# A change to a kernel

A Trainium2 kernel in raw Bass. Each change is traced through the code before it is run; then its result is given, and at the end why.

## The inputs

From the reference program:

~~~python
kernel_name = 'mk_xattn_seq_d1_seqx_r2_56a0f2'
~~~

The reference program's inputs, by name, type and shape:

~~~text
x: float32 [16, 256, 512]
ctx_1024: float32 [16, 256, 512]
L0_xattn_Wk: float32 [512, 512]
L0_xattn_bk: float32 [512]
L0_xattn_Wv: float32 [512, 512]
L0_xattn_bv: float32 [512]
L0_xattn_Wo: float32 [512, 512]
L0_xattn_bo: float32 [512]
L0_xattn_gammas: float32 [16, 1, 1]
L0_xattn_ln1_w: float32 [512]
L0_xattn_ln1_b: float32 [512]
L0_xattn_W1: float32 [2048, 512]
L0_xattn_b1: float32 [2048]
L0_xattn_W2: float32 [512, 2048]
L0_xattn_b2: float32 [512]
L0_xattn_ln2_w: float32 [512]
L0_xattn_ln2_b: float32 [512]
~~~

## The kernel

This version passes the check below. Parts that the changes do not touch are left out, as marked.

~~~python
from contextlib import ExitStack
import concourse.bass as bass
from concourse import mybir
F32 = mybir.dt.float32
F32R = mybir.dt.float32r
I32 = mybir.dt.int32
ALU = mybir.AluOpType
ACT = mybir.ActivationFunctionType
P = 128
NEG = -1e32
EPS_LN = 1e-5
TE_MIN = 1e-5
R_TINY = 1e-30
def build(nc, x_rows, x_t, ctx_t, wk, bk, wv, bv, wo, bo, gammas, ln1_w, ln1_b,
          w1, b1, w2, b2, ln2_w, ln2_b, out):
    B, S, D = x_rows.shape
    H = gammas.shape[0]
    F = b1.shape[1] * P
    DK = D // H
    KT = D // P
    RT = S // P
    NQ = D // P
    HQ = P // DK
    FT = F // P
    SCALE = 1.0 / float(DK) ** 0.5
    assert RT == 2 and HQ == 4 and NQ == 4 and S == 256 and FT == 16 and B % 2 == 0 and B >= 8
    R = P // HQ
    NB = S // R
    WIDTH = [R * (b + 1) for b in range(NB)]
    ORDER = [b for n in range(NB // 2) for b in (NB // 2 + n, NB // 2 - 1 - n)]
    W_AT = {b: sum(WIDTH[a] + 1 for a in ORDER[:n]) for n, b in enumerate(ORDER)}
    QW = sum(WIDTH) + NB
    PAIR = QW // (NB // 2)
    SLOT = {b: b - NB // 2 if b >= NB // 2 else NB - 1 - b for b in range(NB)}
    S_GROUPS = ((7, 2, 0), (6, 4), (5, 3, 1))
    NS = len(S_GROUPS)
    P_AT = {b: P * b if b < NB // 2 else P * (NB // 2) + S * (b - NB // 2) for b in range(NB)}
    PW = P_AT[NB - 1] + S
# ... lines 39 to 43 left out
    with ExitStack() as whole:
        def sem(name):
            return whole.enter_context(nc.semaphore(name))
        def tensor(name, shape, dt=F32, stack=whole):
            return stack.enter_context(nc.sbuf_tensor(name, shape, dt))
        bank = [whole.enter_context(nc.psum_tensor(f"bank{i}", [P, 512], F32)) for i in range(8)]
        s_bank, pt_bank, av_bank, pj_bank, h_bank, y_bank = bank[0:2], bank[2], bank[3], bank[4], bank[5], bank[6:8]
        with ExitStack() as loaded:
            wk_raw, wv_raw, wo_raw = (tensor(n, [P, KT, D], F32, loaded) for n in ("wk_raw", "wv_raw", "wo_raw"))
            x_raw, c_raw = (tensor(n, [P, KT, S], F32, loaded) for n in ("x_raw", "c_raw"))
            ring_raw = tensor("ring_raw", [P, 8, 2, 512], F32, loaded)
        wk_lo, wv_lo, wo_lo = (tensor(n, [P, KT, D], F32R) for n in ("wk_lo", "wv_lo", "wo_lo"))
        x_lo, c_lo = (tensor(n, [P, KT, S], F32R) for n in ("x_lo", "c_lo"))
        w_ring = tensor("w_ring", [P, 8, 2, 512], F32R)
        ident = tensor("ident", [P, P])
        tiny = tensor("tiny", [P, 1])
        eps = tensor("eps", [P, 1])
# ... lines 61 to 68 stand in the diff
        s_sb = tensor("s_sb", [P, 2, QW])
        w_sb = tensor("w_sb", [P, 2, QW])
# ... lines 71 to 77 stand in the diff
        u_sb = tensor("u_sb", [P, RT, D])
        rows = tensor("rows", [P, 2, RT, D])
        xt_hi, xt_lo = (tensor(n, [P, KT, S], F32R) for n in ("xt_hi", "xt_lo"))
        h_sb = tensor("h_sb", [P, 2, S])
        h_hi, h_lo = (tensor(n, [P, 2, 2, S], F32R) for n in ("h_hi", "h_lo"))
        bo_bc, l1w_bc, l1b_bc, l2w_bc, l2b_bc = (
            tensor(n, [P, D]) for n in ("bo_bc", "l1w_bc", "l1b_bc", "l2w_bc", "l2b_bc"))
        bk_col, bv_col, b2_col, nb2_col = (tensor(n, [P, KT]) for n in ("bk_col", "bv_col", "b2_col", "nb2_col"))
        b1_col = tensor("b1_col", [P, FT])
        g_in = tensor("g_in", [P, NQ])
        gamma2 = tensor("gamma2", [P, NQ])
        m1, nm1, zi, gz, m2, nm2, z2 = (tensor(n, [P, NQ, NB]) for n in ("m1", "nm1", "zi", "gz", "m2", "nm2", "z2"))
# ... lines 90 to 92 left out
        iota_i = cc_sb[:, 0].bitcast(I32)
        g_tmp = cc_sb[:, 1, 0:8 * NQ].rearrange("p (n c) -> p n c", n=8)
# ... lines 95 to 122 left out
        r_ok = sem("r_ok")
        log_ok = sem("log_ok")
        root_ok = sem("root_ok")
        te_ok = sem("te_ok")
        clip_ok = sem("clip_ok")
        s2_ok = sem("s2_ok")
        nm2_ok = sem("nm2_ok")
        p_ok = sem("p_ok")
        pt_mm = sem("pt_mm")
# ... lines 132 to 140 stand in the diff
        u_ok = sem("u_ok")
        bn1_ok = sem("bn1_ok")
        mv1_ok = sem("mv1_ok")
        ve1_ok = sem("ve1_ok")
        rstd1_ok = sem("rstd1_ok")
        scaled1_ok = sem("scaled1_ok")
        x1_ok = sem("x1_ok")
        raw_in = [sem(f"raw_in{n}") for n in range(4)]
        ffw_hi_ok = sem("ffw_hi_ok")
# ... lines 150 to 180 left out
        def _(sp):
# ... lines 182 to 225 left out
            with nc.allow_non_contiguous_dma(reason="short vectors, once"):
                for h in range(HQ):
                    sp.dma_start(g_in[R * h:R * h + R, :],
                                 gammas.rearrange("(c h) -> h c", h=HQ)[h].partition_broadcast(R)).then_inc(col_in, 16)
                raw_weight(1, wv_raw, wv)
                sp.dma_start(bv_col[:], bv.rearrange("(k p) -> p k", p=P)).then_inc(col_in, 16)
# ... lines 232 to 240 left out
            def step(i, now, last, ffn, done, ahead):
                for c in range(NQ):
                    if c == 0 and ffn:
# ... lines 244 to 247 left out
                    if c == 1:
                        if ffn:
# ... lines 250 to 253 left out
                        if ffn:
                            w1_behind(i - 2, 5)
                            w2_behind(i - 2, 4)
                    if c == 2:
                        if ffn:
# ... lines 259 to 265 left out
                        if ffn:
                            w1_behind(i - 2, 7)
                            w2_behind(i - 2, 6)
                    if c == 3:
                        if ffn:
# ... lines 271 to 291 left out
        def _(pe):
            def queries_keys(i, c):
                cols = slice(P * c, P * c + P)
                for n, (hi, lo) in enumerate(((x_hi, x_lo), (c_hi, c_lo))):
                    if c == 0:
                        pe.wait_ge(xc_lo_ok, 2 * i + n + 1)
                    for k in range(KT):
                        mm = three_passes(pj_bank[:, n * S:(n + 1) * S], wk_hi[:, k, cols], wk_lo[:, k, cols],
                                          hi[:, k], lo[:, k], k == 0, k == KT - 1)
                mm.then_inc(qk_mm, 1)
            def values(i, t):
                if i == 0 and t == 0:
                    pe.wait_ge(w_lo_ok, 1)
                at = slice(P * t, P * t + P)
                for k in range(KT):
                    mm = three_passes(pj_bank[:], c_hi[:, k, at], c_lo[:, k, at], wv_hi[:, k], wv_lo[:, k],
                                      k == 0, k == KT - 1)
                mm.then_inc(v_mm, 1)
            def project_rows(i, t):
                if t == 0:
                    pe.wait_ge(w_lo_ok, 2)
                    pe.wait_ge(cc_lo_ok, NQ * i + NQ)
                at = slice(P * t, P * t + P)
                for k in range(KT):
                    mm = three_passes(pj_bank[:], cc_hi[:, k, at], cc_lo[:, k, at], wo_hi[:, k], wo_lo[:, k],
                                      k == 0, k == KT - 1)
                mm.then_inc(wo_mm, 1)
            def scores(i, c, g):
                if g == 0:
                    pe.wait_ge(qk_ok, NQ * i + c + 1)
                n = NS * c + g
                if n >= 2 or i > 0:
                    pe.wait_ge(s_ok, NS * NQ * i + n - 1)
                at = 0
                for b in S_GROUPS[g]:
                    for h in range(HQ):
                        on = slice(DK * h, DK * h + DK)
                        mm = nc.tensor.matmul(s_bank[n % 2][on, at:at + WIDTH[b]],
                                              qk_sb[on, c % 2, 0, R * b:R * b + R],
                                              qk_sb[on, c % 2, 1, S - WIDTH[b]:S], start=True, stop=True,
                                              skip_group_check=True)
# ... lines 333 to 339 stand in the diff
                    at = (P_AT[m], P_AT[m + NB // 2] + P, P_AT[m + NB // 2])[n]
                    mm = nc.tensor.transpose(pt_bank[:, P * m:P * m + P], p_sb[:, at:at + P], ident[:])
                mm.then_inc(pt_mm, 1)
            def attend(i, c):
# ... lines 344 to 354 stand in the diff
                    for h in range(HQ):
                        feat = DK * (HQ * c + h)
# ... lines 357 to 366 stand in the diff
                if half == 0:
                    pe.wait_ge(x1_ok, RT * i + RT)
                    if i > 0:
                        pe.wait_ge(h_ok, NP * i)
                else:
                    pe.wait_ge(xt_hi_ok, KT * i + 2)
                    pe.wait_ge(xt_lo_ok, KT * i + 2)
                for k in (0, 1):
                    for t in range(RT):
                        mm = nc.tensor.transpose(h_bank[:, S * k + P * t:S * k + P * t + P],
                                                 rows[:, i % 2, t, P * (2 * half + k):P * (2 * half + k) + P], ident[:])
                mm.then_inc(xt_mm, 1)
            def hidden(i, p):
                g = NP * i + p
                if p == 0:
                    pe.wait_ge(xt_hi_ok, KT * i + KT)
                    pe.wait_ge(xt_lo_ok, KT * i + KT)
                else:
                    pe.wait_ge(h_ok, g)
                pe.wait_ge(w1_in[p % 2], 16 * ((NP // 2) * i + p // 2 + 1))
                for r in range(2):
                    for k in range(KT):
                        hi, lo = (w_ring[:, 2 * (p % 2) + r, part, P * k:P * k + P] for part in range(2))
                        mm = three_passes(h_bank[:, S * r:S * r + S], hi, lo, xt_hi[:, k], xt_lo[:, k],
                                          k == 0, k == KT - 1)
                mm.then_inc(h_mm, 1)
            def add_hidden(i, p):
                g = NP * i + p
                pe.wait_ge(h_lo_ok, g + 1)
                pe.wait_ge(w2_in[p % 2], 16 * ((NP // 2) * i + p // 2 + 1))
                for r in range(2):
                    f = 2 * p + r
                    for t in range(RT):
                        if f == 0 and i > 0:
                            pe.wait_ge(y_ok, RT * (i - 1) + t + 1)
                        at = slice(P * t, P * t + P)
                        hi, lo = (w_ring[:, 4 + 2 * (p % 2) + r, part] for part in range(2))
                        mm = three_passes(y_bank[t][:], h_hi[:, p % 2, r, at], h_lo[:, p % 2, r, at], hi, lo,
                                          f == 0, f == FT - 1)
                mm.then_inc(y_step, 1)
# ... lines 407 to 418 stand in the diff
                    pe.wait_ge(qk_ok, 1)
                    values(0, 0)
# ... lines 421 to 435 stand in the diff
                if ffn:
# ... lines 437 to 460 stand in the diff
                if last:
                    pe.wait_ge(qk_ok, min(NQ * i + 3, NQ * B))
# ... lines 463 to 482 stand in the diff
                        pe.wait_ge(qk_ok, NQ * i + 3)
                    queries_keys(i, 3)
                if ffn:
                    hidden(i - 2, 7)
                if now:
                    attend(i, 0)
                if last:
# ... lines 490 to 516 stand in the diff
                    pe.wait_ge(qk_ok, NQ * i + 5)
                    values(i + 1, 0)
                if last:
                    add_hidden(i - 1, 0)
            pe.wait_ge(wk_lo_ok, 1)
            queries_keys(0, 0)
            pe.wait_ge(const_ok, CONSTS)
            over_batches(step)
        @block.scalar
        def _(act):
            nc.scalar.preload_act_table_set("natural_log_exp_and_others")
            def weight_high(n, hi, raw):
                act.wait_ge(wraw_in[n], 16)
                nc.scalar.copy(hi[:], raw[:]).then_inc(w_hi_ok, 1)
            def qk_copy(i, c):
# ... lines 532 to 536 left out
                nc.scalar.activation(qk_sb[:, c % 2], pj_bank[:].rearrange("p (n s) -> p n s", n=2),
                                     ACT.Identity, bias=bk_col[:, c:c + 1]).then_inc(qk_ok, 1)
            def value_rows(i, t):
                act.wait_ge(v_mm, RT * i + t + 1)
                if t == 0 and i >= 2:
                    act.wait_ge(av_mm, NQ * (i - 2) + NQ)
                nc.scalar.copy(v_sb[:, i % 2, t], pj_bank[:]).then_inc(v_ok, 1)
            def first_exp(i, c):
                act.wait_ge(nm1_ok, NQ * i + c + 1)
                if NQ * i + c >= 2:
                    act.wait_ge(p_ok, HQ * (NQ * i + c - 1))
                for b in ORDER:
                    at = slice(W_AT[b], W_AT[b] + WIDTH[b] + 1)
                    e = nc.scalar.activation(w_sb[:, c % 2, at], s_sb[:, c % 2, at], ACT.Exp, scale=SCALE,
                                             bias=nm1[:, c, b:b + 1])
                e.then_inc(e1_ok, 1)
            def effect(i, c):
                act.wait_ge(r_ok, NQ * i + c + 1)
                nc.scalar.activation(w_sb[:, c % 2], w_sb[:, c % 2], ACT.Ln, bias=tiny[:]).then_inc(log_ok, 1)
                act.wait_ge(log_ok, NQ * i + c + 1)
                nc.scalar.activation(w_sb[:, c % 2], w_sb[:, c % 2], ACT.Exp, scale=0.5).then_inc(root_ok, 1)
                act.wait_ge(root_ok, NQ * i + c + 1)
                nc.scalar.activation(w_sb[:, c % 2], w_sb[:, c % 2], ACT.Exp, scale=-1.0).then_inc(te_ok, 1)
            def second_exp(i, c, half):
                if half == 0:
                    act.wait_ge(nm2_ok, NQ * i + c + 1)
                if c >= 1 or i > 0:
                    act.wait_ge(pt_mm, 12 * i + 3 * (c - 1) + (1 if half == 0 else 3))
                for b in range(NB // 2 * half, NB // 2 * half + NB // 2):
                    at = P_AT[b] + (P if b < NB // 2 else S) - WIDTH[b]
                    e = nc.scalar.activation(p_sb[:, at:at + WIDTH[b]],
                                             w_sb[:, c % 2, W_AT[b]:W_AT[b] + WIDTH[b]], ACT.Exp, scale=SCALE,
                                             bias=nm2[:, c, b:b + 1], accum_out=z2[:, c, b:b + 1])
                    if b % 2 == 1:
                        e.then_inc(p_ok, 1)
            def turned(i, c, n):
                act.wait_ge(pt_mm, 12 * i + 3 * c + n + 1)
# ... lines 574 to 589 stand in the diff
                if i > 0:
                    act.wait_ge(x1_ok, RT * i)
                nc.scalar.activation(rstd1[:], mv1[:, :, 1], ACT.Ln, bias=eps[:]).then_inc(ve1_ok, 1)
                act.wait_ge(ve1_ok, i + 1)
                nc.scalar.activation(rstd1[:], rstd1[:], ACT.Exp, scale=-0.5).then_inc(rstd1_ok, 1)
            def deviation2(i):
                act.wait_ge(mv2_ok, RT * i + RT)
                if i > 0:
                    act.wait_ge(out_ok, RT * i)
                nc.scalar.activation(rstd2[:], mv2[:, :, 1], ACT.Ln, bias=eps[:]).then_inc(ve2_ok, 1)
                act.wait_ge(ve2_ok, i + 1)
                nc.scalar.activation(rstd2[:], rstd2[:], ACT.Exp, scale=-0.5).then_inc(rstd2_ok, 1)
            def rows_high(i, half):
# ... lines 603 to 607 left out
                for k in (2 * half, 2 * half + 1):
                    nc.scalar.activation(xt_hi[:, k], h_bank[:, S * (k % 2):S * (k % 2) + S], ACT.Identity,
                                         bias=nb2_col[:, k:k + 1]).then_inc(xt_hi_ok, 1)
            def relu(i, p):
# ... lines 612 to 617 left out
                for r in range(2):
                    e = nc.scalar.activation(h_sb[:, r], h_bank[:, S * r:S * r + S], ACT.Relu,
                                             bias=b1_col[:, 2 * p + r:2 * p + r + 1])
                e.then_inc(h_ok, 1)
            def hidden_high(i, p):
# ... lines 623 to 625 left out
                    act.wait_ge(y_step, g - 1)
                nc.scalar.copy(h_hi[:, p % 2], h_sb[:]).then_inc(h_hi_ok, 1)
            def split_high(f):
                n = f % 4
                act.wait_ge(raw_in[n], 32 * (f // 4 + 1))
                nc.scalar.copy(w_ring[:, 2 * n:2 * n + 2, 0],
                               ring_raw[:, 2 * n:2 * n + 2, 1]).then_inc(ffw_hi_ok, 1)
            def features(i, p):
                relu(i, p)
# ... lines 635 to 647 stand in the diff
                    value_rows(0, 0)
# ... lines 649 to 684 stand in the diff
                if now:
                    second_exp(i, 0, 1)
# ... lines 687 to 737 stand in the diff
                    split_high(f)
            weight_high(0, wk_hi, wk_raw)
            act.wait_ge(gam_dve, 1)
            nc.scalar.activation(g_tmp[:, 1], g_tmp[:, 0], ACT.Exp).then_inc(gam_act, 1)
            weight_high(1, wv_hi, wv_raw)
            act.wait_ge(col_in, 16 * COLS)
            qk_copy(0, 0)
            weight_high(2, wo_hi, wo_raw)
            act.wait_ge(const_ok, CONSTS)
            over_batches(step)
        @block.vector
        def _(dve):
# ... lines 750 to 761 left out
            def then(ins):
                chain[0] += 1
                ins.then_inc(gam_dve, 1)
                dve.wait_ge(gam_dve, chain[0])
            minus_abs, y, two_y, inv, z, zz, acc, sp = (g_tmp[:, n] for n in range(8))
            then(nc.vector.scalar_tensor_tensor(minus_abs, g_in[:], -1.0, g_in[:], ALU.mult, ALU.min))
            dve.wait_ge(gam_act, 1)
            then(nc.vector.tensor_scalar(two_y, y, 2.0, None, ALU.add))
            then(nc.vector.reciprocal(inv, two_y))
            then(nc.vector.tensor_tensor(z, y, inv, ALU.mult))
            then(nc.vector.tensor_tensor(zz, z, z, ALU.mult))
            then(nc.vector.tensor_scalar(acc, zz, 1.0 / 15, None, ALU.mult))
            for n in range(13, 1, -2):
                then(nc.vector.scalar_tensor_tensor(acc, acc, 1.0 / n, zz, ALU.add, ALU.mult))
            then(nc.vector.scalar_tensor_tensor(acc, acc, 1.0, z, ALU.add, ALU.mult))
            then(nc.vector.tensor_scalar(acc, acc, 2.0, None, ALU.mult))
            then(nc.vector.scalar_tensor_tensor(sp, g_in[:], 0.0, acc, ALU.max, ALU.add))
            then(nc.vector.tensor_tensor(gamma2[:], sp, sp, ALU.mult))
            weight_low(1, wv_lo, wv_hi, wv_raw).then_inc(w_lo_ok, 1)
            dve.wait_ge(const_ok, CONSTS)
# ... lines 782 to 786 left out
            def mask_scores(i, c, g):
                n = NS * c + g
                dve.wait_ge(s_mm, NS * NQ * i + n + 1)
                at = 0
                for b in S_GROUPS[g]:
                    m = nc.vector.tensor_tensor_reduce(
                        out=s_sb[:, c % 2, W_AT[b] + 1:W_AT[b] + 1 + WIDTH[b]], in0=s_bank[n % 2][:, at:at + WIDTH[b]],
                        in1=mask[:, 0:WIDTH[b]], scale=1.0, scalar=NEG, op0=ALU.add, op1=ALU.max,
                        accum_out=m1[:, c, b:b + 1])
                    at += WIDTH[b]
                m.then_inc(s_ok, 1)
                if g == NS - 1:
                    dve.wait_ge(s_ok, NS * (NQ * i + c + 1))
                    nc.vector.tensor_scalar(nm1[:, c], m1[:, c], -SCALE, None, ALU.mult).then_inc(nm1_ok, 1)
            def running_sums(i, c):
                dve.wait_ge(e1_ok, NQ * i + c + 1)
                nc.vector.tensor_tensor_scan(w_sb[:, c % 2], carry[:], w_sb[:, c % 2], 0.0,
                                             ALU.mult, ALU.add).then_inc(scan_ok, 1)
                dve.wait_ge(scan_ok, NQ * i + c + 1)
                top = WIDTH[NB // 2]
                nc.vector.reciprocal(zi[:, c, 0:NB // 2], w_sb[:, c % 2, top:QW:PAIR + R])
                nc.vector.reciprocal(zi[:, c, NB // 2:NB], w_sb[:, c % 2, PAIR - 1:QW:PAIR]).then_inc(zi_ok, 1)
                dve.wait_ge(zi_ok, NQ * i + c + 1)
                nc.vector.tensor_scalar(gz[:, c], zi[:, c], gamma2[:, c:c + 1], None, ALU.mult).then_inc(gz_ok, 1)
                dve.wait_ge(gz_ok, NQ * i + c + 1)
                for b in ORDER:
                    w = w_sb[:, c % 2, W_AT[b]:W_AT[b] + WIDTH[b]]
                    r = nc.vector.scalar_tensor_tensor(w, w, gz[:, c, SLOT[b]:SLOT[b] + 1], dist[:, 0:WIDTH[b]],
                                                       ALU.mult, ALU.mult)
                r.then_inc(r_ok, 1)
            def decayed_scores(i, c):
                dve.wait_ge(te_ok, NQ * i + c + 1)
                nc.vector.tensor_scalar(w_sb[:, c % 2], w_sb[:, c % 2], TE_MIN, None, ALU.max).then_inc(clip_ok, 1)
                dve.wait_ge(clip_ok, NQ * i + c + 1)
                for b in ORDER:
                    w = w_sb[:, c % 2, W_AT[b]:W_AT[b] + WIDTH[b]]
                    r = nc.vector.tensor_tensor_reduce(
                        out=w, in0=w, in1=s_sb[:, c % 2, W_AT[b] + 1:W_AT[b] + 1 + WIDTH[b]], scale=1.0, scalar=NEG,
                        op0=ALU.mult, op1=ALU.max, accum_out=m2[:, c, b:b + 1])
# ... lines 826 to 845 stand in the diff
                dve.wait_ge(wo_mm, RT * i + t + 1)
                nc.vector.tensor_tensor(u_sb[:, t], pj_bank[:], u_sb[:, t], ALU.add).then_inc(u_ok, 1)
            def moments1(i):
                for t in range(RT):
                    dve.wait_ge(u_ok, RT * i + t + 1)
                    nc.vector.bn_stats(bn1[:, t], u_sb[:, t]).then_inc(bn1_ok, 1)
                for t in range(RT):
                    dve.wait_ge(bn1_ok, RT * i + t + 1)
                    nc.vector.bn_aggr(mv1[:, t], bn1[:, t]).then_inc(mv1_ok, 1)
            def weigh1(i):
                for t in range(RT):
                    dve.wait_ge(mv1_ok, RT * i + t + 1)
                    nc.vector.scalar_tensor_tensor(u_sb[:, t], u_sb[:, t], mv1[:, t, 0:1], l1w_bc[:],
                                                   ALU.subtract, ALU.mult).then_inc(scaled1_ok, 1)
            def shift1(i):
# ... lines 861 to 865 left out
                for t in range(RT):
                    dve.wait_ge(scaled1_ok, RT * i + t + 1)
                    nc.vector.scalar_tensor_tensor(rows[:, i % 2, t], u_sb[:, t], rstd1[:, t:t + 1], l1b_bc[:],
                                                   ALU.mult, ALU.add).then_inc(x1_ok, 1)
            def rows_low(i, half):
                dve.wait_ge(xt_hi_ok, KT * i + 2 * half + 2)
                for k in (2 * half, 2 * half + 1):
                    nc.vector.scalar_tensor_tensor(xt_lo[:, k], h_bank[:, S * (k % 2):S * (k % 2) + S],
                                                   nb2_col[:, k:k + 1], xt_hi[:, k].bitcast(F32),
                                                   ALU.add, ALU.subtract).then_inc(xt_lo_ok, 1)
            def hidden_low(i, p):
                dve.wait_ge(h_hi_ok, NP * i + p + 1)
                nc.vector.tensor_tensor(h_lo[:, p % 2], h_sb[:], h_hi[:, p % 2].bitcast(F32),
                                        ALU.subtract).then_inc(h_lo_ok, 1)
# ... lines 880 to 889 left out
                    nc.vector.bn_aggr(mv2[:, t], bn2[:, t]).then_inc(mv2_ok, 1)
            def finish_rows(i):
                for t in range(RT):
                    dve.wait_ge(mv2_ok, RT * i + t + 1)
                    nc.vector.scalar_tensor_tensor(rows[:, i % 2, t], rows[:, i % 2, t], mv2[:, t, 0:1], l2w_bc[:],
                                                   ALU.subtract, ALU.mult).then_inc(scaled2_ok, 1)
                dve.wait_ge(rstd2_ok, i + 1)
                for t in range(RT):
                    dve.wait_ge(scaled2_ok, RT * i + t + 1)
# ... lines 899 to 960 stand in the diff
                    residual(i - 1, 1)
                    moments1(i - 1)
                if now:
                    mask_scores(i, 2, 2)
                if last:
                    weigh1(i - 1)
# ... lines 967 to 989 stand in the diff
                if ffn:
                    add_rows(i - 2)
                if now:
                    running_sums(i, 3)
# ... lines 994 to 1001 stand in the diff
        @block.gpsimd
        def _(pool):
            made = [0]
            def then(ins):
                made[0] += 1
                ins.then_inc(const_ok, 1)
                pool.wait_ge(const_ok, made[0])
            def inputs_high(i):
                pool.wait_ge(xraw_in, 16 * i + 16)
                nc.gpsimd.tensor_copy(x_hi[:], x_raw[:]).then_inc(xc_hi_ok, 1)
                pool.wait_ge(craw_in, 16 * i + 16)
# ... lines 1013 to 1019 stand in the diff
            for b in range(NB):
                then(nc.gpsimd.memset(carry[:, W_AT[b]:W_AT[b] + 1], 0.0))
                then(nc.gpsimd.memset(s_sb[:, :, W_AT[b]:W_AT[b] + 1], NEG))
            then(nc.gpsimd.tensor_copy(dist[:], iota_i))
            for h in range(HQ):
# ... lines 1025 to 1033 stand in the diff
            pool.wait_ge(col_in, 16 * COLS)
            nc.gpsimd.tensor_scalar(nb2_col[:], b2_col[:], -1.0, None, ALU.mult).then_inc(const_ok, 1)
            pool.wait_ge(cons_in, 16 * 6)
            pool.wait_ge(const_ok, CONSTS + 1)
            nc.gpsimd.tensor_tensor(l1b_bc[:], l1b_bc[:], b2_bc, ALU.add).then_inc(col_ok, 1)
            def add_bias(i):
                pool.wait_ge(xrow_in, 16 * i + 16)
                nc.gpsimd.tensor_tensor(u_sb[:], u_sb[:], bo_bc[:].unsqueeze(1).broadcast_to([P, RT, D]),
                                        ALU.add).then_inc(xb_ok, 1)
            def step(i, now, last, ffn, done, ahead):
                if i == 0:
                    add_bias(0)
                if ahead:
                    inputs_high(i + 1)
# ... lines 1048 to 1054 stand in the diff
    import concourse.bacc as bacc
    from concourse.bass_utils import run_bass_kernel_spmd
    a = {k.removeprefix("L0_xattn_"): np.asarray(v) for k, v in inputs.items()}
    x, ctx = a["x"], a["ctx_1024"]
    B, S, D = x.shape
    F = a["b1"].shape[0]
    kt, ft = D // P, F // P
    def features_first(t):
        return t.reshape(B, S, kt, P).transpose(0, 3, 2, 1)
# ... lines 1064 to 1077 left out
    out = nc.dram_tensor("out", (B, S, D), F32, kind="ExternalOutput").ap()
# ... lines 1079 to 1081 left out
~~~

## The check

Each version is built for the chip and then run in the instruction-level simulator with its race detector on. The run must end, and the outputs must be finite and agree with the reference within bounds. A version can fail by a data race, a semaphore race, a deadlock, NaN or inf, wrong values, a read of memory that it has not written, or a refusal by the build. The simulator fills memory that was never written with NaN and refuses most reads of bytes that still belong to an earlier tile. The race detector takes semaphore waits and drains, with what follows from them, as order. Queue order serves between TensorE's matmuls and transposes, except in the row-tile case below; on another engine it does not order a compute instruction's write after an earlier compute instruction's read, whatever the distance. It also counts as data races, when nothing orders them, two engines on one PSUM bank and 32-partition quadrant, reads included; two matmuls from different row tiles of one tiling mode into one bank and quadrant; and two Pool instructions in which different Q7 cores both read or both write the same 16 partitions, the cores being counted from each operand's start partition. A wait on an engine's compute instruction covers its earlier compute instructions. Most reads of SBUF or PSUM bytes last written under another tensor's name are refused, padding included.

## Change 1, to the kernel above

~~~diff
--- before.py
+++ after.py
@@ -61,8 +61,6 @@
         mask = tensor("mask", [P, S])
         dist = tensor("dist", [P, S])
         carry = tensor("carry", [P, QW])
-        head_ones = tensor("head_ones", [P, P])
-        delta = tensor("delta", [P, R])
         wk_hi, wv_hi, wo_hi = (tensor(n, [P, KT, D], F32R) for n in ("wk_hi", "wv_hi", "wo_hi"))
         x_hi, c_hi = (tensor(n, [P, KT, S], F32R) for n in ("x_hi", "c_hi"))
         qk_sb = tensor("qk_sb", [P, 2, 2, S])
@@ -71,7 +69,6 @@
         p_sb = tensor("p_sb", [P, PW])
         pt_sb = tensor("pt_sb", [P, 3, P * NB // 2])
         v_sb = tensor("v_sb", [P, 2, RT, D])
-        zi_wide = tensor("zi_wide", [P, NB, R])
         cc_sb = tensor("cc_sb", [P, 2, S])
         cc_hi = tensor("cc_hi", [P, NQ, S], F32R)
         cc_lo = tensor("cc_lo", [P, NQ, S], F32R)
@@ -132,9 +129,7 @@
         pt_ok = sem("pt_ok")
         av_mm = sem("av_mm")
         zi2_ok = sem("zi2_ok")
-        wide_ok = sem("wide_ok")
-        zi_row_ok = sem("zi_row_ok")
-        cc_ok = sem("cc_ok")
+        pn_ok = sem("pn_ok")
         cc_hi_ok = sem("cc_hi_ok")
         cc_lo_ok = sem("cc_lo_ok")
         xb_ok = sem("xb_ok")
@@ -333,7 +328,7 @@
                     at += WIDTH[b]
                 mm.then_inc(s_mm, 1)
             def transposes(i, c, n):
-                pe.wait_ge(p_ok, 16 * i + HQ * c + (2, 4, 4)[n])
+                pe.wait_ge(pn_ok, 2 * (NQ * i + c) + (1, 2, 2)[n])
                 if not (i == 0 and c == 0 and n == 0):
                     pe.wait_ge(pt_ok, 12 * i + 3 * c + n)
                 for m in range(NB // 2):
@@ -344,11 +339,9 @@
                 pe.wait_ge(pt_ok, 12 * i + 3 * c + 3)
                 if c == 0:
                     pe.wait_ge(v_ok, RT * i + RT)
-                if c > 0 or i > 0:
-                    pe.wait_ge(cc_ok, NQ * i + c)
-                pe.wait_ge(wide_ok, NQ * i + c + 1)
-                nc.tensor.matmul(av_bank[:, S:2 * S], head_ones[:], zi_wide[:].rearrange("p b r -> p (b r)"),
-                                 start=True, stop=True, skip_group_check=True)
+                if c > 1 or i > 0:
+                    pe.wait_ge(cc_lo_ok, NQ * i + c - 1)
+                av = av_bank[:, S * (c % 2):S * (c % 2) + S]
                 upper = pt_sb[:, 0:2].rearrange("p n (b h r) -> p (n b) h r", h=HQ, r=R)
                 lower = pt_sb[:, 2].rearrange("p (b h r) -> p b h r", h=HQ, r=R)
                 for part in range(2):
@@ -357,10 +350,10 @@
                         on = slice(DK * h, DK * h + DK)
                         lhs = v_sb[:, i % 2, 1 - part, feat:feat + DK]
                         if part == 0:
-                            nc.tensor.matmul(av_bank[on, 0:S], lhs, upper[:, :, h],
+                            nc.tensor.matmul(av[on, 0:S], lhs, upper[:, :, h],
                                              start=True, stop=False, skip_group_check=True)
                         else:
-                            mm = nc.tensor.matmul(av_bank[on, P:S], lhs, lower[:, :, h],
+                            mm = nc.tensor.matmul(av[on, P:S], lhs, lower[:, :, h],
                                                   start=False, stop=True, skip_group_check=True)
                 mm.then_inc(av_mm, 1)
             def turn_rows(i, half):
@@ -407,12 +400,10 @@
             def step(i, now, last, ffn, done, ahead):
                 if now:
                     scores(i, 0, 0)
+                if ffn:
+                    hidden(i - 2, 2)
                 if last:
                     transposes(i - 1, 2, 0)
-                if ffn:
-                    hidden(i - 2, 2)
-                if last:
-                    transposes(i - 1, 2, 1)
                 if now:
                     scores(i, 0, 1)
                 if i == 0:
@@ -421,15 +412,17 @@
                 if ffn:
                     add_hidden(i - 2, 1)
                 if last:
-                    transposes(i - 1, 2, 2)
+                    transposes(i - 1, 2, 1)
                 if now:
                     scores(i, 0, 2)
                     pe.wait_ge(v_ok, RT * i + 1)
                     queries_keys(i, 1)
                 if last:
+                    transposes(i - 1, 2, 2)
+                if ffn:
+                    hidden(i - 2, 3)
+                if last:
                     attend(i - 1, 2)
-                if ffn:
-                    hidden(i - 2, 3)
                 if now:
                     pe.wait_ge(qk_ok, NQ * i + 2)
                     values(i, 1)
@@ -437,24 +430,25 @@
                     add_hidden(i - 2, 2)
                 if now:
                     scores(i, 1, 0)
+                if ffn:
+                    hidden(i - 2, 4)
                 if last:
                     transposes(i - 1, 3, 0)
-                if ffn:
-                    hidden(i - 2, 4)
+                if now:
+                    scores(i, 1, 1)
                 if last:
                     transposes(i - 1, 3, 1)
-                if now:
-                    scores(i, 1, 1)
                 if ffn:
                     add_hidden(i - 2, 3)
                 if last:
                     transposes(i - 1, 3, 2)
                 if now:
                     scores(i, 1, 2)
+                if last:
+                    attend(i - 1, 3)
+                if now:
                     pe.wait_ge(v_ok, RT * i + 2)
                     queries_keys(i, 2)
-                if last:
-                    attend(i - 1, 3)
                 if ffn:
                     hidden(i - 2, 5)
                     add_hidden(i - 2, 4)
@@ -463,20 +457,21 @@
                     project_rows(i - 1, 0)
                 if now:
                     scores(i, 2, 0)
+                if ffn:
+                    hidden(i - 2, 6)
+                if now:
                     transposes(i, 0, 0)
-                if ffn:
-                    hidden(i - 2, 6)
-                if now:
-                    transposes(i, 0, 1)
                     scores(i, 2, 1)
                 if last:
                     pe.wait_ge(u_ok, RT * (i - 1) + 1)
                     project_rows(i - 1, 1)
+                if now:
+                    transposes(i, 0, 1)
                 if ffn:
                     add_hidden(i - 2, 5)
                 if now:
+                    scores(i, 2, 2)
                     transposes(i, 0, 2)
-                    scores(i, 2, 2)
                     if last:
                         pe.wait_ge(u_ok, RT * i)
                     else:
@@ -490,27 +485,27 @@
                     turn_rows(i - 1, 0)
                 if now:
                     scores(i, 3, 0)
+                if ffn:
+                    add_hidden(i - 2, 6)
+                if now:
                     transposes(i, 1, 0)
-                if ffn:
-                    add_hidden(i - 2, 6)
-                if now:
                     scores(i, 3, 1)
                 if last:
                     turn_rows(i - 1, 1)
+                if ffn:
+                    add_hidden(i - 2, 7)
                 if now:
                     transposes(i, 1, 1)
                     scores(i, 3, 2)
-                if ffn:
-                    add_hidden(i - 2, 7)
+                if last:
+                    hidden(i - 1, 0)
                 if now:
                     transposes(i, 1, 2)
-                if last:
-                    hidden(i - 1, 0)
-                if now:
-                    attend(i, 1)
                 if ahead:
                     pe.wait_ge(qk_ok, NQ * i + 4)
                     queries_keys(i + 1, 0)
+                if now:
+                    attend(i, 1)
                 if last:
                     hidden(i - 1, 1)
                 if ahead:
@@ -574,16 +569,11 @@
                 if n == 0 and (c >= 1 or i > 0):
                     act.wait_ge(av_mm, NQ * i + c)
                 nc.scalar.copy(pt_sb[:, n], pt_bank[:]).then_inc(pt_ok, 1)
-            def reciprocals(i, c):
+            def concat_high(i, c):
                 act.wait_ge(av_mm, NQ * i + c + 1)
-                if c >= 2 or i > 0:
-                    act.wait_ge(cc_lo_ok, NQ * i + c - 1)
-                nc.scalar.copy(cc_sb[:, c % 2], av_bank[:, S:2 * S]).then_inc(zi_row_ok, 1)
-            def concat_high(i, c):
-                act.wait_ge(cc_ok, NQ * i + c + 1)
                 if c == 0 and i > 0:
                     act.wait_ge(wo_mm, RT * i)
-                nc.scalar.activation(cc_hi[:, c], cc_sb[:, c % 2], ACT.Identity,
+                nc.scalar.activation(cc_hi[:, c], av_bank[:, S * (c % 2):S * (c % 2) + S], ACT.Identity,
                                      bias=bv_col[:, c:c + 1]).then_inc(cc_hi_ok, 1)
             def deviation1(i):
                 act.wait_ge(mv1_ok, RT * i + RT)
@@ -635,13 +625,12 @@
                 hidden_high(i, p)
             def step(i, now, last, ffn, done, ahead):
                 if last:
+                    effect(i - 1, 3)
+                if ffn:
+                    features(i - 2, 2)
+                if last:
                     turned(i - 1, 2, 0)
-                    effect(i - 1, 3)
-                if ffn:
-                    features(i - 2, 2)
-                if last:
                     turned(i - 1, 2, 1)
-                    turned(i - 1, 2, 2)
                 if now:
                     first_exp(i, 0)
                 if i == 0:
@@ -649,36 +638,31 @@
                 if now:
                     qk_copy(i, 1)
                 if last:
-                    reciprocals(i - 1, 2)
+                    turned(i - 1, 2, 2)
                     second_exp(i - 1, 3, 0)
                 if ffn:
                     features(i - 2, 3)
                 if last:
                     second_exp(i - 1, 3, 1)
+                    concat_high(i - 1, 2)
                 if done:
                     deviation2(i - 3)
                 if now:
                     value_rows(i, 1)
-                if last:
-                    concat_high(i - 1, 2)
                 for f in split_in(NQ * i):
                     split_high(f)
+                if now:
+                    effect(i, 0)
+                if ffn:
+                    features(i - 2, 4)
                 if last:
                     turned(i - 1, 3, 0)
-                if now:
-                    effect(i, 0)
-                if ffn:
-                    features(i - 2, 4)
-                if last:
                     turned(i - 1, 3, 1)
                     turned(i - 1, 3, 2)
+                    concat_high(i - 1, 3)
                 if now:
                     first_exp(i, 1)
                     qk_copy(i, 2)
-                if last:
-                    reciprocals(i - 1, 3)
-                    concat_high(i - 1, 3)
-                if now:
                     second_exp(i, 0, 0)
                 if ffn:
                     features(i - 2, 5)
@@ -687,51 +671,49 @@
                 for f in split_in(NQ * i + 1):
                     split_high(f)
                 if now:
+                    effect(i, 1)
+                if ffn:
+                    features(i - 2, 6)
+                if now:
                     turned(i, 0, 0)
-                    effect(i, 1)
-                if ffn:
-                    features(i - 2, 6)
-                if now:
                     turned(i, 0, 1)
                 if last:
                     deviation1(i - 1)
                 if now:
+                    first_exp(i, 2)
                     turned(i, 0, 2)
-                    first_exp(i, 2)
                     qk_copy(i, 3)
                     second_exp(i, 1, 0)
                 if ffn:
                     features(i - 2, 7)
                 if now:
-                    reciprocals(i, 0)
                     second_exp(i, 1, 1)
+                    concat_high(i, 0)
                 for f in split_in(NQ * i + 2):
                     split_high(f)
                 if last:
                     rows_high(i - 1, 0)
                 if now:
+                    effect(i, 2)
                     turned(i, 1, 0)
-                    concat_high(i, 0)
-                    effect(i, 2)
                 if last:
                     rows_high(i - 1, 1)
                 if now:
                     turned(i, 1, 1)
+                    first_exp(i, 3)
+                if last:
+                    features(i - 1, 0)
+                if now:
                     turned(i, 1, 2)
-                    first_exp(i, 3)
-                if last:
-                    features(i - 1, 0)
-                if now:
-                    reciprocals(i, 1)
-                    second_exp(i, 2, 0)
                 if ahead:
                     qk_copy(i + 1, 0)
                 if now:
+                    second_exp(i, 2, 0)
+                    concat_high(i, 1)
+                if last:
+                    features(i - 1, 1)
+                if now:
                     second_exp(i, 2, 1)
-                if last:
-                    features(i - 1, 1)
-                if now:
-                    concat_high(i, 1)
                 if ahead:
                     value_rows(i + 1, 0)
                 for f in split_in(NQ * i + 3):
@@ -826,20 +808,19 @@
                 r.then_inc(s2_ok, 1)
                 dve.wait_ge(s2_ok, NQ * i + c + 1)
                 nc.vector.tensor_scalar(nm2[:, c], m2[:, c], -SCALE, None, ALU.mult).then_inc(nm2_ok, 1)
-            def totals(i, c):
+            def normalise(i, c):
                 dve.wait_ge(p_ok, 16 * i + HQ * c + HQ)
                 nc.vector.reciprocal(z2[:, c], z2[:, c]).then_inc(zi2_ok, 1)
                 dve.wait_ge(zi2_ok, NQ * i + c + 1)
-                if c > 0 or i > 0:
-                    dve.wait_ge(av_mm, NQ * i + c)
-                nc.vector.tensor_tensor(zi_wide[:], z2[:, c].unsqueeze(2).broadcast_to([P, NB, R]),
-                                        delta[:].unsqueeze(1).broadcast_to([P, NB, R]), ALU.mult).then_inc(wide_ok, 1)
-            def concat(i, c):
-                dve.wait_ge(zi_row_ok, NQ * i + c + 1)
-                nc.vector.tensor_tensor(cc_sb[:, c % 2], av_bank[:, 0:S], cc_sb[:, c % 2], ALU.mult).then_inc(cc_ok, 1)
+                for b in range(NB):
+                    at = P_AT[b] + (P if b < NB // 2 else S) - WIDTH[b]
+                    p = p_sb[:, at:at + WIDTH[b]]
+                    n = nc.vector.tensor_scalar(p, p, z2[:, c, b:b + 1], None, ALU.mult)
+                    if b % (NB // 2) == NB // 2 - 1:
+                        n.then_inc(pn_ok, 1)
             def concat_low(i, c):
                 dve.wait_ge(cc_hi_ok, NQ * i + c + 1)
-                nc.vector.scalar_tensor_tensor(cc_lo[:, c], cc_sb[:, c % 2], bv_col[:, c:c + 1],
+                nc.vector.scalar_tensor_tensor(cc_lo[:, c], av_bank[:, S * (c % 2):S * (c % 2) + S], bv_col[:, c:c + 1],
                                                cc_hi[:, c].bitcast(F32), ALU.add, ALU.subtract).then_inc(cc_lo_ok, 1)
             def residual(i, t):
                 dve.wait_ge(xb_ok, i + 1)
@@ -899,62 +880,58 @@
                     nc.vector.scalar_tensor_tensor(rows[:, i % 2, t], rows[:, i % 2, t], rstd2[:, t:t + 1], l2b_bc[:],
                                                    ALU.mult, ALU.add).then_inc(out_ok, 1)
             def step(i, now, last, ffn, done, ahead):
-                if last:
-                    totals(i - 1, 2)
                 if ffn:
                     hidden_low(i - 2, 1)
                 if now:
                     mask_scores(i, 0, 0)
+                if last:
+                    decayed_scores(i - 1, 3)
+                if now:
                     mask_scores(i, 0, 1)
-                if last:
-                    decayed_scores(i - 1, 3)
+                if ffn:
+                    hidden_low(i - 2, 2)
                 if now:
                     mask_scores(i, 0, 2)
-                if ffn:
-                    hidden_low(i - 2, 2)
                 if done:
                     moments2(i - 3)
                 if now:
                     running_sums(i, 0)
-                if last:
-                    concat(i - 1, 2)
                 if ffn:
                     hidden_low(i - 2, 3)
                 if last:
+                    normalise(i - 1, 3)
                     concat_low(i - 1, 2)
                 if i == 0:
                     weight_low(2, wo_lo, wo_hi, wo_raw).then_inc(w_lo_ok, 1)
                 for f in split_in(NQ * i):
                     split_low(f)
-                if last:
-                    totals(i - 1, 3)
                 if done:
                     finish_rows(i - 3)
                 if now:
                     mask_scores(i, 1, 0)
+                    decayed_scores(i, 0)
                     mask_scores(i, 1, 1)
-                    decayed_scores(i, 0)
                 if ffn:
                     hidden_low(i - 2, 4)
                 if now:
                     mask_scores(i, 1, 2)
                 if last:
-                    concat(i - 1, 3)
                     concat_low(i - 1, 3)
                 if now:
                     running_sums(i, 1)
                 if ffn:
                     hidden_low(i - 2, 5)
+                if now:
+                    normalise(i, 0)
                 for f in split_in(NQ * i + 1):
                     split_low(f)
                 if now:
-                    totals(i, 0)
                     mask_scores(i, 2, 0)
                 if last:
                     residual(i - 1, 0)
                 if now:
+                    decayed_scores(i, 1)
                     mask_scores(i, 2, 1)
-                    decayed_scores(i, 1)
                 if ffn:
                     hidden_low(i - 2, 6)
                 if last:
@@ -967,23 +944,22 @@
                     shift1(i - 1)
                 if now:
                     running_sums(i, 2)
-                    concat(i, 0)
                 if ffn:
                     hidden_low(i - 2, 7)
+                if now:
+                    normalise(i, 1)
+                    concat_low(i, 0)
                 for f in split_in(NQ * i + 2):
                     split_low(f)
-                if now:
-                    totals(i, 1)
                 if last:
                     rows_low(i - 1, 0)
                 if now:
-                    concat_low(i, 0)
                     mask_scores(i, 3, 0)
+                    decayed_scores(i, 2)
                     mask_scores(i, 3, 1)
                 if last:
                     rows_low(i - 1, 1)
                 if now:
-                    decayed_scores(i, 2)
                     mask_scores(i, 3, 2)
                 if ahead:
                     inputs_low(i + 1)
@@ -994,8 +970,8 @@
                 if last:
                     hidden_low(i - 1, 0)
                 if now:
-                    concat(i, 1)
                     concat_low(i, 1)
+                    normalise(i, 2)
                 for f in split_in(NQ * i + 3):
                     split_low(f)
             over_batches(step)
@@ -1013,7 +989,7 @@
                 nc.gpsimd.tensor_copy(c_hi[:], c_raw[:]).then_inc(xc_hi_ok, 1)
             for h in range(HQ):
                 then(nc.gpsimd.iota(iota_i[R * h:R * h + R], pattern=[[1, S]], base=1 - R, channel_multiplier=1))
-            for t, value in ((mask, 0.0), (ident, 0.0), (delta, 0.0), (head_ones, 0.0), (tiny, R_TINY), (eps, EPS_LN)):
+            for t, value in ((mask, 0.0), (ident, 0.0), (tiny, R_TINY), (eps, EPS_LN)):
                 then(nc.gpsimd.memset(t[:], value))
             inputs_high(0)
             then(nc.gpsimd.memset(carry[:], 1.0))
@@ -1025,9 +1001,6 @@
                 on = slice(R * h, R * h + R)
                 then(nc.gpsimd.affine_select(out=mask[on, 0:R], in_=mask[on, 0:R], compare_op=ALU.is_ge, fill=NEG,
                                              base=1 - R, pattern=[[1, R]], channel_multiplier=1))
-                then(nc.gpsimd.affine_select(out=delta[on], in_=delta[on], compare_op=ALU.not_equal, fill=1.0,
-                                             base=0, pattern=[[-1, R]], channel_multiplier=1))
-                then(nc.gpsimd.memset(head_ones[on, on], 1.0))
             then(nc.gpsimd.affine_select(out=ident[:], in_=ident[:], compare_op=ALU.not_equal, fill=1.0, base=0,
                                          pattern=[[-1, P]], channel_multiplier=1))
             then(nc.gpsimd.memset(p_sb[:], 0.0))
@@ -1048,7 +1021,7 @@
                 if last and now:
                     add_bias(i)
             over_batches(step)
-CONSTS = 4 + 6 + 1 + 16 + 1 + 12 + 1 + 1
+CONSTS = 4 + 4 + 1 + 16 + 1 + 4 + 1 + 1
 COLS = 8
 def kernel(**inputs):
     import numpy as np
~~~

### Trace

1. Hunks in order.
- `head_ones`, `delta` and `zi_wide` are removed. Semaphores `wide_ok`, `zi_row_ok` and `cc_ok` go; `pn_ok` is new.
- `transposes` waits on `pn_ok` instead of `p_ok`.
- `attend` loses the `head_ones` matmul and the waits on `cc_ok` and `wide_ok`. It gains `cc_lo_ok >= NQ*i+c-1` and writes `av_bank` (bank 3) at columns `S*(c%2)`.
- The PE `step` is reordered.
- ACT `reciprocals` is removed; `concat_high` waits on `av_mm` and reads `av_bank`. The ACT `step` is reordered.
- On DVE, `totals` becomes `normalise`, which scales `p_sb` in place. `concat` is removed, `concat_low` reads `av_bank`, and the DVE `step` is reordered.
- Pool drops the setup of `delta` and `head_ones`; `CONSTS` changes.

2. `CONSTS`. The Pool `then` calls are 4 iotas, 4 memsets, 1 carry memset, 16 in the block loop, 1 `dist` copy, 4 mask selects, 1 `ident` select and 1 `p_sb` memset. That makes 32, equal to 4+4+1+16+1+4+1+1.

3. `pn_ok` counts. `normalise` increments at b=3 and b=7, twice per chunk g=4i+c. Transposes n=0 read blocks 0..3 (`P_AT[m]`) and wait for 2g+1. For n=1,2 they read blocks 4..7 and wait for 2g+2. The DVE order is (0,0), (0,1), (0,2), then (0,3) in step 1, so the values rise 2, 4, 6, 8 as required.

4. `p_sb` and `z2`. `normalise` waits `p_ok >= 16i+4c+4`, which covers all eight writes of `second_exp`, and `zi2_ok` orders the scalar read after the reciprocal. The next `second_exp` half 0 waits `pt_mm >= 12i+3(c-1)+1`; that transpose followed `pn_ok` 2g+1, so blocks 0..3 are already scaled. Half 1 waits for +3, behind `pn_ok` 2g+2. The `z2[:, c]` rewrite comes four chunks later, behind the same chain. An fp32 pointer scalar with SBUF operands is legal on DVE.

5. Data in each half of bank 3. `attend(g)` waits `cc_lo_ok >= g-1`, meaning `concat_low(g-2)`, the last reader of the same half, has finished. `concat_low` follows `concat_high` through `cc_hi_ok`. All `start=True` matmuls of a chunk precede its `start=False` ones, and matmuls complete in order. A `start=True` of chunk g clears written-bits over the other half but leaves its data, and that half's group is finished. By address, the halves are sound.

6. Is the bank free when `attend(g)` writes? Both halves are columns 0..255 and 256..511 of the single tensor `bank3`, one 2 KiB bank. `attend` writes all four quadrants (`on` = 0:32 up to 96:128), and both concat instructions read all 128 partitions. The Trainium skill, page "PSUM — Partial Sum Buffer", states that two engines on one bank and quadrant collide even at disjoint columns, and that guarding must go by bank. The check counts this as a data race. So `attend(g)` must be ordered against `concat_high(g-1)` and `concat_low(g-1)`, and `cc_lo_ok >= g-1` reaches only g-2. The removed `cc_ok >= NQ*i+c` wait covered the previous chunk's readers of the bank. Another path is needed.

7. ACT reader, `concat_high(g-1)` against `attend(g)`. `attend(g)` waits `pt_ok >= 12i+3c+3`, the copy in `turned(i,c,2)`. In ACT order, `concat_high(0,0)` precedes `turned(0,1,2)`, `concat_high(0,1)` precedes `turned(0,2,2)`, `concat_high(0,2)` precedes `turned(0,3,2)`, and `concat_high(0,3)` precedes `turned(1,0,2)`. A wait on an ACT compute instruction covers the earlier compute ones, so `pt_ok` closes this pair.

8. DVE reader, pair `concat_low(0,0)` and `attend(0,1)`. On DVE, `concat_low(i,0)` precedes `mask_scores(i,3,0)`. On PE, `scores(0,3,2)` has n=11 and waits `s_ok >= 10`, which is `mask_scores(0,3,0)`. It is issued before `attend(0,1)`, so the pair is closed.

9. Pair `concat_low(0,1)` and `attend(0,2)`. DVE issues `concat_low(i,1)` and then `normalise(i,2)`. `transposes(0,2,0)` waits `pn_ok >= 5`, raised inside `normalise(0,2)`, and precedes `attend(0,2)`. Ordered.

10. Pair `concat_low(0,2)` and `attend(0,3)`, both in step 1. The DVE order is now `normalise(0,3)`, then `concat_low(0,2)`, so `pn_ok` 7 and 8 come before the read and do not cover it. After it come `split_low`, `finish_rows` when done, then `mask_scores(1,1,0)`. On PE the order is `scores(1,1,0)`, `transposes(0,3,0)`, `scores(1,1,1)`, `transposes(0,3,1)`, `transposes(0,3,2)`, `scores(1,1,2)`, `attend(0,3)`. `scores(1,1,2)` has n=5 and waits `s_ok >= 12+5-1 = 16`. Step 0 gives 12 increments and `mask_scores(1,0,*)` gives 13..15, so 16 is `mask_scores(1,1,0)`, issued after `concat_low(0,2)`. The change placed `attend(i-1,3)` behind `scores(i,1,2)`, and that wait closes the pair whenever `now` holds.

11. Pair `concat_low(0,3)` and `attend(1,0)`. `concat_low(0,3)` precedes `normalise(1,0)` on DVE, and `transposes(1,0,0)` waits `pn_ok >= 9`. Closed.

12. The last step with `last` true, i=B. `over_batches` is left out; the flags `now`, `last` and the bound `min(NQ*i+3, NQ*B)` show a step with `last` true and `now` false. There `scores(i,1,2)` is not issued. The waits before `attend(B-1,3)` on PE, with g=4B-1, include these:
- `pn_ok >= 2g+2`, raised before `concat_low(B-1,2)`.
- `cc_lo_ok >= g-1 = 4B-2`, which is `concat_low(B-1,1)`; `concat_low(B-1,2)` raises it to 4B-1.
- `h_lo_ok` in `add_hidden(B-2,3)`, raised by `hidden_low(B-2,3)`, issued before `normalise`.
- `hidden(B-2,4)` waits on `h_ok` (ACT) and `w1_in`.
- `pt_ok` from `turned(B-1,3,2)`. Before it ACT issues `concat_high(B-1,2)`, `features(B-2,4)` and possibly `split_high`.

13. Does ACT carry a DVE event later than `concat_low(B-1,2)` into `pt_ok`? After that read DVE issues `finish_rows(B-3)`, then `hidden_low(B-2,4)`. The latter waits on `hidden_high(B-2,4)`, so `features(B-2,4)` can depend on `hidden_low` no later than p=3. `deviation2(B-3)` waits `mv2_ok`, from `moments2`, earlier than the read. The waits in `relu` and `hidden_high` are partly left out, as are the SP waits behind `w1_in` and `w2_in`. A printed DVE producer after the read is `out_ok` from `finish_rows(B-3)`; the printed SP lines show no weight load of pair 3 or 4 waiting on it. On the printed lines, nothing orders DVE's read of columns 0..255 in `concat_low(B-1,2)` against the matmuls of `attend(B-1,3)` into columns 256..511 of the same bank and quadrants.

14. Deadlock in the new orders, step 1. `normalise(0,3)` needs `second_exp(0,3,1)`, which needs `transposes(0,2,2)`. That needs `turned(0,2,1)`, issued earlier on ACT. `concat_high(0,3)` needs `attend(0,3)`, which needs `mask_scores(1,1,0)`; the own wait of this is only for `scores(1,1,0)`. `turned(1,0,2)` follows `first_exp(1,2)`, and PE issues `scores(1,2,2)` before `transposes(1,0,2)`. `attend(1,1)` follows `queries_keys(2,0)`, while `concat_high(1,1)` follows `qk_copy(2,0)`. No cycle shows in these chains.

15. Values. `p_sb` rows are head by query, and `z2[:, c, b]` is the per-row total, so scaling before the transpose equals the old scaling afterwards. The zero padding outside `WIDTH[b]` is untouched. `cc_sb` keeps only its early use as `iota_i` and `g_tmp`.

16. Weighing. Counts, data order by address, steady-state bank order and arithmetic hold. The one open place is the drain step, where the `s_ok` wait that separates `concat_low(i-1,2)` from `attend(i-1,3)` disappears with `now`. The detector goes by ordering, so the missing order counts on any schedule. The expected result is a PSUM bank conflict on bank 3 in step B.

Verdict before the run: it fails with a data race (chance of passing: 22 in 100).

### Result

The version failed with a data race.

~~~text
PsumBankConflict: PSUM bank conflict (core 0): PE WRITE(bank3) and the earlier DVE READ(bank3) both use PSUM bank 3, partitions 0-31, and nothing orders them: the earlier instruction is DVE instruction #4176 and engine PE is only synchronized with DVE instructions through #4175.
Prior Instruction I-21162 : DVE TensorScalarPtr wait:S[cc_hi_ok]>=63 out=[dt.float32r@cc_lo_set+512:[[1024, 128], [1, 256]]] in=[dt.float32@bank3_set:[[512, 128], [1, 256]], dt.float32@bv_col_set+2:[[4, 128], [1, 1]], dt.float32@cc_hi_set+512:[[1024, 128], [1, 256]]] op0=AluOpType.add reverse0=False op1=AluOpType.subtract reverse1=False apply_transpose=False is_tensor_scalar_addr=False is_scalar_tensor_tensor=True is_tensor_tensor_scan=False negate_second_output=False  update:S[cc_lo_ok]++1
Current Instruction I-12258 :  PE Matmult wait:S[cc_lo_ok]>=62 out=[dt.float32@bank3_set+256:[[512, 32], [1, 256]]] in=[dt.float32@pt_sb_set:[[1536, 128], [128, 8], [1, 32]], dt.float32@v_sb_set+1920:[[2048, 128], [1, 32]]] start_tensor_calc=True stop_tensor_calc=False tile_size=(128, 32) tile_position=(0, 0) 
~~~

## Trying a fix

Step 13 found this fault. The DVE read's `cc_hi_ok>=63` is `concat_low(15,2)`; the PE write's `cc_lo_ok>=62` at `bank3` column 256 is `attend(15,3)`, so B is 16. `attend` must wait for the previous chunk's read in every step, not for g-2.

~~~diff
--- before.py
+++ after.py
@@ -340,6 +340,6 @@
                 if c == 0:
                     pe.wait_ge(v_ok, RT * i + RT)
-                if c > 1 or i > 0:
-                    pe.wait_ge(cc_lo_ok, NQ * i + c - 1)
+                if c > 0 or i > 0:
+                    pe.wait_ge(cc_lo_ok, NQ * i + c)
                 av = av_bank[:, S * (c % 2):S * (c % 2) + S]
                 upper = pt_sb[:, 0:2].rearrange("p n (b h r) -> p (n b) h r", h=HQ, r=R)
~~~

`cc_lo_ok >= g` follows both of chunk g-1's bank 3 readers, because `concat_low` waits for `concat_high`. Steady steps already imply this order. In step 16, `concat_low(15,2)` needs `attend(15,2)`, `normalise(15,3)` and earlier hidden work, all issued before `attend(15,3)`, so no cycle shows. No tensor or count is added. The risk left is a second fault later in the drain, in left-out lines. Chance of passing: 88 in 100.

The patched version passed the check.

The pass confirms that the added order closes the race and adds no deadlock; it does not test either line alone, and the patched version was not run on a chip. The patch cures the fault. It gives up no permitted overlap: one bank forbids `attend` beside the previous chunk's `concat_low`, whichever half each of them uses. The rest of the change stays.

## Why change 1 failed

The Trainium skill, page "PSUM — Partial Sum Buffer", gives the rule that decides: two engines on one bank and quadrant must be ordered, even at disjoint columns. Before the change, `attend` waited `cc_ok >= NQ * i + c`, behind the last reads of the bank, since `concat_low` read `cc_sb`. On a chip, an overlap raises a collision error and can corrupt the read.

The trace in hindsight. Steps 12 and 13 decided it, after step 6 set the bank rule and step 10 found the `s_ok` cover that exists only under `now`. Step 10 credits the change with an order that was already there: before it, `attend(i - 1, 3)` also came after `scores(i, 1, 2)`, and the change only moved it ahead of `queries_keys(i, 2)`. Step 12 inferred the step without `now` from the flags, since `over_batches` is left out; the message's waits match its 4B-2 and 4B-1 with B = 16. Step 13 rested on the left-out waits in `relu`, `hidden_high` and on SP; the message settles that doubt, since PE is synchronized only up to the DVE instruction before the read. The pass of the patched version supports steps 2 to 4, 14 and 15 in the simulator; it does not test whether the wait that step 5 relies on is enough for the data, since the patch replaces that wait with a stronger one.

To carry over. When a PSUM tile is double-buffered in two halves of one bank, check that the writer is ordered, directly or through other waits, after the previous chunk's readers of the other half on other engines, in every quadrant that they share. Where that order comes from a wait under a flag such as `now`, recount it for the final steps in which the flag is false.
